# A change to a kernel

A Trainium2 kernel in Tile for eight cores. Each change is traced through the code before it is run; then its result is given, and at the end why.

## The inputs

From the reference program:

~~~python
kernel_name = 'mk_seq_postln_d1_jaxref_r8_bc137d'
~~~

The reference program's inputs, by name, type and shape, before any split over the cores:

~~~text
L0_attn_x: bfloat16 [4, 1024, 128]
L0_attn_W_in: bfloat16 [384, 128]
L0_attn_W_out: bfloat16 [128, 192]
L0_attn_conv_w: bfloat16 [192, 1, 3]
L0_attn_conv_b: bfloat16 [192]
L0_attn_dt_w: bfloat16 [192, 192]
L0_attn_dt_b: bfloat16 [192]
L0_attn_A: bfloat16 [192]
L0_attn_Dp: bfloat16 [192]
L0_ffn_gate_w: bfloat16 [8, 128]
L0_ffn_w1: bfloat16 [8, 128, 128]
L0_ffn_b1: bfloat16 [8, 128]
L0_ffn_w2: bfloat16 [8, 128, 128]
L0_ffn_b2: bfloat16 [8, 128]
L0_ffn_w3: bfloat16 [8, 128, 128]
L0_ffn_b3: bfloat16 [8, 128]
L0_ffn_sw1: bfloat16 [128, 128]
L0_ffn_sb1: bfloat16 [128]
L0_ffn_sw2: bfloat16 [128, 128]
L0_ffn_sb2: bfloat16 [128]
L0_ffn_sw3: bfloat16 [128, 128]
L0_ffn_sb3: bfloat16 [128]
~~~

## The kernel

This version passes the check below.

~~~python
import concourse.tile as tile
from concourse import mybir, bass
from concourse.libnrt import PhysicalAddress, get_fabric, logical_to_physical_core_id
BF = mybir.dt.bfloat16
F32 = mybir.dt.float32
ET = mybir.EngineType
OP = mybir.AluOpType
AF = mybir.ActivationFunctionType
AX = mybir.AxisListType
NARM = 128
def input_shard_spec():
    return {}
def _pa(arm, r):
    base = arm.logical - arm.logical % 8
    return PhysicalAddress.from_phys(
        logical_to_physical_core_id(base + r, arm.node_id_4), node_id=arm.node_id_4
    )
def _mask(a, b):
    return get_fabric().get_dma_mask(a.rid, int(a.se_id), b.rid, int(b.se_id))
def _first(m, n):
    return sum(1 << i for i in [i for i in range(16) if m >> i & 1][:n])
def kernel(tc, ins, outs):
    nc = tc.nc
    out = outs[0]
    I = {k.replace("L0_attn_", "").replace("L0_ffn_", ""): v for k, v in ins.items()}
    xf = I["x"][:, :, :].rearrange("b l d -> (b l) d")
    of = out[:, :, :].rearrange("b l d -> (b l) d")
    act = nc.scalar.activation
    mm = nc.tensor.matmul
    V = nc.vector
    G = nc.gpsimd
    with tc.tile_pool(name="sb", bufs=1) as sb, tc.tile_pool(name="wk", bufs=4) as wk, \
            tc.psum_pool(name="ps", bufs=1) as ps, \
            tc.manual_schedule(engines={ET.PE, ET.Activation, ET.DVE, ET.Pool, ET.SP}):
        nth = [0]
        def psum(tag, dt=F32, cols=512):
            if tag == "h3":
                nth[0] += 1
                tag = "h3" + "abc"[nth[0] % 3]
            return ps.tile([128, cols], dt, name="ps_" + tag, tag=tag, bufs=2 if tag in ("h1", "y") else 1)
        def T(shape, name, dt=BF):
            return sb.tile(shape, dt, name=name)
        xin = T([128, 2, 2, 128], "xin")
        xh = T([2, 128], "xh")
        allo = T([128, 8, 4, 128], "allo")
        car = T([128, 3], "car", F32)
        carr = T([128, 3], "carr", F32)
        cars = T([128, 2], "cars", F32)
        fold = T([128, 128], "fold", F32)
        shift = T([128, 128], "shift", F32)
        win = T([96, 4, 128], "win")
        cwb = T([128, 192, 3], "cwb")
        dtw = T([96, 2, 192], "dtw")
        wo = T([128, 192], "wo")
        vr = T([4, 192], "vr")
        vf = T([128, 2, 4], "vf", F32)
        bcol = T([128, 2, 9], "bcol")
        ge = T([8, 128], "ge")
        gec = T([8, 128], "gec")
        gw = T([128, 8], "gw")
        b2 = T([128, 128], "b2")
        w1 = T([128, 9, 128], "w1")
        w3 = T([128, 9, 128], "w3")
        w2r = T([128, 9, 128], "w2r")
        w2 = T([128, 9, 128], "w2")
        w2m = T([128, 9], "w2m", F32)
        b2r = T([128, 128], "b2r")
        b2m = T([128, 1], "b2m", F32)
        ident = T([128, 128], "ident")
        cen = T([128, 128], "cen")
        zz = T([128, 512], "zz")
        ct = T([128, 512], "ct")
        eps = T([128, 1], "eps", F32)
        def dummies(n, dep=None):
            p = psum("cb")
            for _ in range(n):
                mm(p[:], lhsT=zz[:, 0:128] if dep is None else dep, rhs=zz[:], start=True, stop=True)
        V.memset(xh[:], 0.0)
        G.dma_start(out=cwb[:], in_=I["conv_w"][:, :, :].rearrange("(a e) o k -> a (e o) k", a=1).to_broadcast([128, 192, 3]))
        for arm in tc.SwitchCoreId([ET.SP], n=NARM):
            r = arm.logical % 8
            nc.sync.dma_start(out=xin[:], in_=xf[r * 512:(r + 1) * 512, :].rearrange("(h p s) d -> p h s d", h=2, s=2))
            row = (r + 1) * 512 if r % 2 == 0 else r * 512 - 1
            dst = 1 if r % 2 == 0 else 0
            nc.sync.dma_start(out=xh[dst:dst + 1, :], in_=xf[row:row + 1, :])
        winr = I["W_in"][:, :].rearrange("(j p) d -> p j d", p=96)
        nc.scalar.preload_act_table(AF.Silu)
        nc.scalar.dma_start(out=win[:, 2:4, :], in_=winr[:, 2:4, :])
        nc.scalar.dma_start(out=win[:, 0:2, :], in_=winr[:, 0:2, :])
        V.memset(zz[:], 0.0)
        V.memset(ident[:], 1.0)
        dummies(4)
        G.affine_select(out=ident[:], in_=ident[:], compare_op=OP.is_equal, fill=0.0, base=0,
                        pattern=[[-1, 128]], channel_multiplier=1)
        for i, nm in enumerate(["conv_b", "dt_b", "A", "Dp"]):
            G.dma_start(out=vr[i:i + 1, :], in_=I[nm][:].rearrange("(o c) -> o c", o=1))
        conv_b, dt_b, Aw, Dp = (vf[:, :, i] for i in range(4))
        nc.sync.dma_start(out=dtw[:], in_=I["dt_w"][:, :].rearrange("(j p) c -> p j c", p=96))
        nc.sync.dma_start(out=wo[:], in_=I["W_out"][:, :])
        nc.sync.dma_start(out=ge[:], in_=I["gate_w"][:, :])
        V.memset(carr[:], 0.0)
        V.memset(eps[:], 1e-5)
        V.memset(b2r[:], 0.0)
        V.memset(ct[:], 1.0)
        wT = T([128, 4, 192], "wT")
        xT = T([128, 514], "xT")
        px = [psum(tag, BF, 1024) for tag in ("h3", "y")]
        for t in range(4):
            nc.tensor.transpose(px[t // 2][:, t % 2 * 128:(t % 2 + 1) * 128], xin[:, t // 2, t % 2, :], ident[:])
        pz = psum("h1", BF, 1024)
        for i in range(2, 4):
            nc.tensor.transpose(pz[:, (i - 2) * 96:(i - 1) * 96], win[:, i, :], ident[:96, :96])
        dummies(1)
        pw = psum("h3", BF, 1024)
        for i in range(2):
            nc.tensor.transpose(pw[:, i * 96:(i + 1) * 96], win[:, i, :], ident[:96, :96])
        nc.tensor.transpose(pw[:, 192:194], xh[:], ident[:2, :2])
        for h, copy in ((0, nc.scalar.copy), (1, nc.vector.tensor_copy)):
            copy(xT[:, 1 + 256 * h:257 + 256 * h].rearrange("d (p s) -> d s p", s=2),
                 px[h][:, 0:256].rearrange("d (s p) -> d s p", s=2))
        V.tensor_copy(out=wT[:, 3, :], in_=pz[:, 0:192])
        for k in (1, 0, 2):
            V.tensor_tensor(out=wT[:, k, :], in0=pw[:, 0:192], in1=cwb[:, :, k], op=OP.mult)
            if k == 1:
                for i in range(2):
                    V.tensor_copy(out=xT[:, 513 * i:513 * i + 1], in_=pw[:, 192 + i:193 + i])
        V.tensor_scalar(out=cen[:], in0=ident[:], scalar1=-1.0 / 128, scalar2=None, op0=OP.add)
        xc, sz, dt, ae, u, w, cs, q, y1, pp = (T([128, 768], nm) for nm in ("xc", "sz", "dt", "ae", "u", "w", "cs", "q", "y1", "pp"))
        dwT = T([128, 3, 192], "dwT")
        woT = T([128, 3, 136], "woT")
        woD = T([128, 3, 136], "woD")
        woC = T([128, 3, 136], "woC")
        G.memset(dwT[:, 1:3, :], 0.0)
        G.memset(woT[:, 1:3, :], 0.0)
        COL = [slice(0, 512), slice(512, 768)]
        J = [slice(0, 1), slice(1, 3)]
        LOW = [slice(0, 64), slice(64, 128)]
        def proj(p, j, ks):
            for k in ks:
                st = dict(start=(k == ks[0]), stop=(k == ks[-1]))
                lo = min(k, 2) if k < 3 else 1
                if j == 0:
                    mm(p[:], lhsT=wT[:, k, 0:128], rhs=xT[:, lo:lo + 512], **st)
                else:
                    for h in range(2):
                        mm(p[LOW[h], 0:256], lhsT=wT[:, k, 128:192], rhs=xT[:, lo + 256 * h:lo + 256 * h + 256], **st)
        for j in range(2):
            p = psum("h3")
            proj(p, j, (3,))
            act(sz[:, COL[j]], p[:, 0:512 - 256 * j], AF.Silu)
        pv = psum("cb", BF, 1024)
        nc.tensor.transpose(pv[:, 0:4], vr[:, 0:128], ident[:4, :4])
        for h in range(2):
            nc.tensor.transpose(pv[LOW[h], 4:8], vr[:, 128:192], ident[:4, :4])
        V.tensor_copy(out=vf[:], in_=pv[:, 0:8].rearrange("p (j i) -> p j i", i=4))
        for j in range(2):
            p = psum("h1")
            proj(p, j, (1, 0, 2))
            act(xc[:, COL[j]], p[:, 0:512 - 256 * j], AF.Silu, bias=conv_b[:, j:j + 1])
        pd = psum("cb", BF, 1024)
        for ej in range(2):
            nc.tensor.transpose(pd[:, ej * 96:(ej + 1) * 96], dtw[:, ej, 0:128], ident[:96, :96])
            for h in range(2):
                nc.tensor.transpose(pd[LOW[h], 192 + ej * 96:192 + (ej + 1) * 96], dtw[:, ej, 128:192], ident[:96, :96])
        def wo_times(p, rhs, n):
            mm(p[:, 0:n], lhsT=wo[:, 0:128], rhs=rhs, start=True, stop=True)
            for h in range(2):
                mm(p[LOW[h], n:2 * n], lhsT=wo[:, 128:192], rhs=rhs, start=True, stop=True)
        po = psum("y")
        wo_times(po, cen[:], 128)
        def parts(dst, src, n):
            V.tensor_copy(out=dst[:, 0], in_=src[:, 0:n])
            for h in range(2):
                V.tensor_copy(out=dst[LOW[h], 1 + h], in_=src[LOW[h], n:2 * n])
        parts(dwT, pd, 192)
        parts(woT[:, :, 0:128], po, 128)
        for i in range(2):
            G.tensor_tensor(out=fold[:, LOW[i]], in0=ident[:, 0:64], in1=ident[:, 64:128], op=OP.add)
        G.memset(shift[:, 0:64], 0.0)
        G.tensor_copy(out=shift[:, 64:128], in_=ident[:, 0:64])
        gst, gmv = T([8, 6], "gst", F32), T([8, 2], "gmv", F32)
        V.bn_stats(out=gst[:], in_=ge[:])
        V.bn_aggr(out=gmv[:], in_=gst[:])
        V.tensor_scalar(out=gec[:], in0=ge[:], scalar1=gmv[:, 0:1], scalar2=None, op0=OP.subtract)
        p = psum("h1")
        mm(p[:], lhsT=dwT[:, 0, 0:128], rhs=xc[:, 0:512], start=True, stop=False)
        for h in range(2):
            mm(p[:, 256 * h:256 * h + 256], lhsT=dwT[:, 1 + h, 0:128], rhs=xc[:, 512:768], start=False, stop=h == 1)
        act(dt[:, COL[0]], p[:], AF.Softplus, bias=dt_b[:, 0:1])
        p = psum("h1")
        for h in range(2):
            mm(p[LOW[h], 0:256], lhsT=dwT[:, 0, 128:192], rhs=xc[:, 256 * h:256 * h + 256], start=True, stop=False)
            mm(p[LOW[h], 0:256], lhsT=dwT[:, 1 + h, 128:192], rhs=xc[:, 512:768], start=False, stop=True)
        act(dt[:, COL[1]], p[:, 0:256], AF.Softplus, bias=dt_b[:, 1:2])
        nc.scalar.preload_act_table_set("natural_log_exp_and_others")
        pg = psum("y", BF, 1024)
        nc.tensor.transpose(pg[:, 0:8], gec[:], ident[:8, :8])
        V.tensor_copy(out=gw[:], in_=pg[:, 0:8])
        pg = psum("h3")
        wo_times(pg, gw[:], 8)
        parts(woT[:, :, 128:136], pg, 8)
        for t, nm in ((w2r, "w2"), (w1, "w1"), (w3, "w3")):
            nc.sync.dma_start(out=t[:, 8, :], in_=I["s" + nm][:, :])
            nc.sync.dma_start(out=t[:, 0:8, :], in_=I[nm][:, :, :].rearrange("e d f -> d e f"))
            if t is w2r:
                G.dma_start(out=b2r[0:8, :], in_=I["b2"][:, :])
                G.dma_start(out=b2r[8:9, :], in_=I["sb2"][:].rearrange("(o f) -> o f", o=1))
        for i, (a, s) in enumerate([("b1", "sb1"), ("b3", "sb3")]):
            G.dma_start(out=bcol[:, i, 0:8], in_=I[a][:, :].rearrange("e f -> f e"))
            G.dma_start(out=bcol[:, i, 8:9], in_=I[s][:].rearrange("(f o) -> f o", o=1))
        cc_cm = tc.collective(replica_groups=[list(range(8))], shared_outs=[carr[:], allo[:]], sems=5)
        cc = cc_cm.__enter__()
        rs = cc.sems[0]
        H = [slice(0, 256), slice(256, 512)]
        for j in range(2):
            G.tensor_tensor(out=pp[:, COL[j]], in0=xc[:, COL[j]], in1=sz[:, COL[j]], op=OP.mult)
            V.tensor_scalar(out=woD[:, J[j], :], in0=woT[:, J[j], :], scalar1=Dp[:, j:j + 1], scalar2=None, op0=OP.mult)
        vs = [psum(tag)[:, 0:128] for tag in ("y", "h3", "y", "h3")]
        lg = [psum("h1"), psum("h3")]
        def vo(t):
            return vs[t]
        def lgt(t):
            return lg[t // 2][:, t % 2 * 8:(t % 2 + 1) * 8]
        def out_proj(t, ch, wgt, stop=False, js=(0, 1)):
            h, o = t // 2, t % 2
            lw = [(ch[:, tok(t)], wgt[:, 0]), (ch[:, 512 + o:768:2], wgt[:, 1 + h])]
            for j in js:
                mm(vo(t), lhsT=lw[j][0], rhs=lw[j][1][:, 0:128], start=False, stop=stop and j == js[-1])
            for j in js:
                mm(lgt(t), lhsT=lw[j][0], rhs=lw[j][1][:, 128:136], start=False, stop=stop and j == js[-1] and t % 2 == 1)
        def tok(t, lo=0):
            return slice(lo + 256 * (t // 2) + t % 2, lo + 256 * (t // 2) + 256, 2)
        for t in range(4):
            mm(vo(t), lhsT=xT[:, tok(t, 1)], rhs=cen[:], start=True, stop=False)
            mm(lgt(t), lhsT=xT[:, tok(t, 1)], rhs=gw[:], start=(t % 2 == 0), stop=False)
        dummies(13)
        for t in range(4):
            out_proj(t, pp, woD)
        dummies(3)
        for j in range(2):
            act(ae[:, COL[j]], dt[:, COL[j]], AF.Exp, scale=Aw[:, j:j + 1])
            V.tensor_tensor(out=u[:, COL[j]], in0=xc[:, COL[j]], in1=dt[:, COL[j]], op=OP.mult)
        V.reduce_sum(out=w2m[:], in_=w2r[:], axis=AX.X)
        V.tensor_scalar(out=w2m[:], in0=w2m[:], scalar1=-1.0 / 128, scalar2=None, op0=OP.mult)
        def center(e):
            act(w2[:, e, :], w2r[:, e, :], AF.Identity, bias=w2m[:, e:e + 1])
        for e in range(5):
            center(e)
        H = [slice(0, 256), slice(256, 512), slice(512, 768)]
        for i in (0, 1, 2):
            V.scalar_tensor_tensor(out=w[:, H[i]], in0=u[:, H[i]], scalar=1.0, in1=ae[:, H[i]],
                                   op0=OP.mult, op1=OP.mult, accum_out=car[:, i:i + 1])
        for i in (0, 2):
            G.tensor_tensor(out=q[:, H[i]], in0=ae[:, H[i]], in1=sz[:, H[i]], op=OP.mult)
        for arm in tc.SwitchCoreId([ET.Pool], n=NARM):
            r = arm.logical % 8
            if r % 2 == 0:
                pa = _pa(arm, r ^ 1)
                cc.remote_dma(carr[:], car[:], remote_sem=rs, pid=pa.pnc, routing_id=pa.rid,
                              dma_engine_mask=_first(_mask(arm.pa, pa), 1))
        for arm in tc.SwitchCoreId([ET.Pool], n=NARM):
            if arm.logical % 2:
                cc.wait_inc(rs, 1, acquire=[carr[:]])
        G.tensor_tensor(out=cars[:, 0:1], in0=carr[:, 0:1], in1=carr[:, 1:2], op=OP.add)
        pcar = psum("cb")
        mm(pcar[:, 0:1], lhsT=shift[:], rhs=car[:, 2:3], start=True, stop=False)
        mm(pcar[:, 0:1], lhsT=fold[:], rhs=carr[:, 2:3], start=False, stop=True)
        G.tensor_tensor(out=q[:, H[1]], in0=ae[:, H[1]], in1=sz[:, H[1]], op=OP.mult)
        act(woC[:, J[0], :], woT[:, J[0], :], AF.Copy, scale=cars[:, 0:1])
        nc.scalar.copy(cars[:, 1:2], pcar[:, 0:1])
        act(woC[:, J[1], :], woT[:, J[1], :], AF.Copy, scale=cars[:, 1:2])
        for e in range(5, 9):
            G.tensor_scalar(out=w2[:, e, :], in0=w2r[:, e, :], scalar1=w2m[:, e:e + 1], scalar2=None, op0=OP.add)
        def scan(i):
            V.tensor_tensor_scan(out=cs[:, H[i]], data0=w[:, H[i]], data1=w[:, H[i]],
                                 initial=car[:, 0:1] if i == 1 else 0.0, op0=OP.add, op1=OP.bypass)
        def carried(h):
            for t in (2 * h, 2 * h + 1):
                out_proj(t, q, woC)
        class LN:
            def __init__(self, src, dst, nm, rstd=None):
                self.src, self.dst = [p[:, 0:128] for p in src], dst
                self.st = T([128, 2, 6], nm + "st", F32)
                self.mv = T([128, 2, 2], nm + "mv", F32)
                self.lv = T([128, 2], nm + "lv", F32)
                self.rstd = T([128, 2], nm + "rs", F32) if rstd is None else rstd
            def stats(self, on_act=(1,)):
                for t in range(2):
                    if t in on_act:
                        act(junk[:], self.src[t], AF.Square, scale=128 ** -0.5, accum_out=self.mv[:, t, 1:2])
                    else:
                        V.bn_stats(out=self.st[:, t, :], in_=self.src[t])
                        V.bn_aggr(out=self.mv[:, t, :], in_=self.st[:, t, :])
            def scales(self):
                act(self.lv[:], self.mv[:, :, 1], AF.Ln, bias=eps[:])
                act(self.rstd[:], self.lv[:], AF.Exp, scale=-0.5)
            def norm2(self, on_act=(1,)):
                for t in range(2):
                    if t in on_act:
                        act(self.dst[:, t, :], self.src[t], AF.Copy, scale=self.rstd[:, t:t + 1])
                    else:
                        V.tensor_scalar(out=self.dst[:, t, :], in0=self.src[t], scalar1=self.rstd[:, t:t + 1], scalar2=None,
                                        op0=OP.mult)
        junk = T([128, 128], "junk")
        x1 = T([128, 4, 128], "x1")
        rs4 = T([128, 4], "rs4", F32)
        x1T = T([128, 512], "x1T")
        L1 = [LN(vs[2 * h:2 * h + 2], x1[:, 2 * h:2 * h + 2], "a%d" % h, rs4[:, 2 * h:2 * h + 2]) for h in range(2)]
        def x1t(h):
            pt = psum("h1", BF, 1024)
            for t in range(2):
                nc.tensor.transpose(pt[:, t * 128:(t + 1) * 128], x1[:, 2 * h + t, :], ident[:])
            return pt
        yo = T([128, 4, 128], "yo")
        def send():
            for arm in tc.SwitchCoreId([ET.Pool], n=NARM):
                r = arm.logical % 8
                pa = _pa(arm, 0)
                def m(s):
                    k = _mask(_pa(arm, s), pa)
                    return k
                for h in range(2):
                    sl = slice(2 * h, 2 * h + 2)
                    if r != 0:
                        cc.remote_dma(allo[:, r, sl], yo[:, sl], remote_sem=cc.sems[1 + 2 * h + (r > 3)],
                                      pid=pa.pnc, routing_id=pa.rid, dma_engine_mask=m(r))
                    else:
                        for i, (lo, hi) in enumerate(((1, 4), (4, 8))):
                            cc.wait_inc(cc.sems[1 + 2 * h + i], sum(bin(m(s)).count("1") for s in range(lo, hi)),
                                        acquire=[allo[:, lo:hi, sl]])
        ofr = of[:, :].rearrange("(r h p s) d -> p r h s d", p=128, h=2, s=2)
        def store():
            for arm in tc.SwitchCoreId([ET.SP], n=NARM):
                if arm.logical % 8 == 0:
                    own = of[0:512, :].rearrange("(h p s) d -> p h s d", h=2, s=2)
                    yor = yo[:].rearrange("p (h s) d -> p h s d", h=2)
                    for h in range(2):
                        nc.sync.dma_start(out=own[:, h], in_=yor[:, h])
                        for lo, hi in ((1, 4), (4, 8)):
                            nc.sync.dma_start(out=ofr[:, lo:hi, h], in_=allo[:, lo:hi, 2 * h:2 * h + 2])
        bc = [128, 2, 8]
        mx, dl, ex, mk, cf = (T([128, 4, 8], nm, F32) for nm in ("mx", "dl", "ex", "mk", "cf"))
        sm, rsm = T([128, 4], "sm", F32), T([128, 4], "rsm", F32)
        c16 = T([128, 4, 8], "c16")
        def top(h):
            rr = lg[h][:, 0:16].rearrange("p (t e) -> p t e", e=8)
            hs = slice(2 * h, 2 * h + 2)
            for t in range(2):
                V.max(out=mx[:, 2 * h + t, :], in_=rr[:, t, :])
            V.tensor_tensor(out=dl[:, hs], in0=rr, in1=mx[:, hs, 0:1].to_broadcast(bc), op=OP.subtract)
        def top2(h):
            rr = lg[h][:, 0:16].rearrange("p (t e) -> p t e", e=8)
            hs = slice(2 * h, 2 * h + 2)
            V.tensor_tensor(out=mk[:, hs], in0=rr, in1=mx[:, hs, 1:2].to_broadcast(bc), op=OP.is_ge)
        def first(x):
            return x[:].rearrange("p (i f) -> p i f", f=256)[:, 0:3:2, :]
        scan(0)
        scan(2)
        carried(0)
        V.tensor_tensor(out=first(y1), in0=first(cs), in1=first(q), op=OP.mult)
        for t in (0, 1):
            out_proj(t, y1, woT, True)
        L1[0].stats((0, 1))
        L1[0].scales()
        carried(1)
        for t in (2, 3):
            out_proj(t, y1, woT, False, (1,))
        dummies(4)
        scan(1)
        L1[0].norm2((0, 1))
        V.tensor_tensor(out=y1[:, H[1]], in0=cs[:, H[1]], in1=q[:, H[1]], op=OP.mult)
        for t in (2, 3):
            out_proj(t, y1, woT, True, (0,))
        pt = x1t(0)
        top(0)
        top2(0)
        L1[1].stats()
        V.tensor_copy(out=x1T[:, H[0]], in_=pt[:, 0:256])
        L1[1].scales()
        top(1)
        dummies(1)
        H3ACT = (7,)
        P, S, g, cbs = {}, {}, {}, {}
        def p1(e, sl=slice(0, 512), tag="h1"):
            P.setdefault(e, [None, None])
            if P[e][0] is None:
                P[e][0] = psum(tag)
            mm(P[e][0][:, sl], lhsT=w1[:, e, :], rhs=x1T[:, sl], start=True, stop=True)
        def p3(e, sl=slice(0, 512)):
            P.setdefault(e, [None, None])
            if P[e][1] is None:
                P[e][1] = psum("h3")
            mm(P[e][1][:, sl], lhsT=w3[:, e, :], rhs=x1T[:, sl], start=True, stop=True)
        p1(0, H[0], "y")
        p3(0, H[0])
        p1(1, H[0])
        V.tensor_tensor(out=dl[:], in0=dl[:], in1=rs4[:].unsqueeze(2).to_broadcast([128, 4, 8]), op=OP.mult)
        L1[1].norm2()
        act(ex[:], dl[:], AF.Exp)
        nc.scalar.preload_act_table(AF.Silu)
        dummies(1)
        pt = x1t(1)
        p3(1, H[0])
        p3(2, H[0])
        top2(1)
        V.reduce_sum(out=sm[:], in_=ex[:], axis=AX.X)
        V.tensor_tensor(out=cf[:], in0=ex[:], in1=mk[:], op=OP.mult)
        V.reciprocal(out=rsm[:], in_=sm[:])
        V.tensor_tensor(out=c16[:], in0=cf[:], in1=rsm[:].unsqueeze(2).to_broadcast([128, 4, 8]), op=OP.mult)
        V.tensor_copy(out=x1T[:, H[1]], in_=pt[:, 0:256])
        V.reduce_sum(out=b2m[:], in_=b2r[:], axis=AX.X)
        G.tensor_scalar(out=b2m[:], in0=b2m[:], scalar1=-1.0 / 128, scalar2=None, op0=OP.mult)
        G.tensor_scalar(out=b2[:], in0=b2r[:], scalar1=b2m[:], scalar2=None, op0=OP.add)
        ys = []
        def yt(t):
            return ys[t]
        def residual(t, tag):
            ys.append(psum(tag)[:, 0:128])
            mm(yt(t), lhsT=x1T[:, t * 128:(t + 1) * 128], rhs=ident[:], start=True, stop=False)
        def bias2(t):
            mm(yt(t), lhsT=ct[:, t * 128:(t + 1) * 128], rhs=b2[:], start=False, stop=False)
        def issue_silu(e):
            S[e] = wk.tile([128, 512], BF, name="s1", tag="s1")
            act(S[e][:], P[e][0][:], AF.Silu, bias=bcol[:, 0, e:e + 1])
        def h3_act(e):
            h3 = wk.tile([128, 512], BF, name="h3e", tag="h3e")
            act(h3[:], P[e][1][:], AF.Identity, bias=bcol[:, 1, e:e + 1])
            P[e] = [P[e][0], h3, P[e][1]]
        def glu(e, sl=slice(0, 512)):
            if e not in g:
                g[e] = wk.tile([128, 512], BF, name="g", tag="g", bufs=9)
            if e in H3ACT:
                V.tensor_tensor(out=g[e][:, sl], in0=P[e][1][:, sl], in1=S[e][:, sl], op=OP.mult)
            else:
                V.scalar_tensor_tensor(out=g[e][:, sl], in0=P[e][1][:, sl], scalar=bcol[:, 1, e:e + 1], in1=S[e][:, sl],
                                       op0=OP.add, op1=OP.mult)
        gc = {}
        def scale(e, eng, sl=slice(0, 512)):
            if e not in gc:
                gc[e] = wk.tile([128, 512], BF, name="gc", tag="gc", bufs=8)
            eng.tensor_tensor(out=gc[e][:, sl], in0=g[e][:, sl], in1=cbs[e][:, sl], op=OP.mult)
        def down(e, tiles=range(4), stop=False):
            for t in tiles:
                mm(yt(t), lhsT=gc.get(e, g[e])[:, t * 128:(t + 1) * 128], rhs=w2[:, e, :], start=False, stop=stop)
        half = [slice(0, 256), slice(256, 512)]
        pc = psum("cb", BF, 1024)
        cbd = T([128, 6, 512], "cbd")
        def bcast(e, dst):
            for t in range(4):
                nc.tensor.transpose(dst[:, t * 128:(t + 1) * 128], c16[:, t, e:e + 1].to_broadcast([128, 128]), ident[:])
        bk = psum("y", BF, 1024)
        bcast(0, bk)
        V.tensor_copy(out=cbd[:, 0, :], in_=bk[:, 0:512])
        p1(0, H[1])
        issue_silu(0)
        for t in range(4):
            nc.tensor.transpose(pc[:8, t * 128:(t + 1) * 128], c16[:, t, :], ident[:])
        V.tensor_copy(out=ct[0:8, :], in_=pc[:8, 0:512])
        for e in (1, 2, 3, 5, 4):
            nc.sync.dma_start(out=cbd[:, e, :], in_=ct[e:e + 1, :].unsqueeze(1).to_broadcast([1, 128, 512]))
        for e in range(6):
            cbs[e] = cbd[:, e, :]
        p1(1, H[1])
        issue_silu(1)
        p3(0, H[1])
        glu(0)
        scale(0, G)
        p1(2)
        issue_silu(2)
        p3(1, H[1])
        bk = psum("cb", BF, 1024)
        for e in (6, 7):
            cbs[e] = bk[:, (e - 6) * 512:(e - 5) * 512]
        bcast(6, cbs[6])
        residual(0, "y")
        bias2(0)
        glu(1)
        scale(1, G)
        p1(3)
        issue_silu(3)
        p3(2, H[1])
        bcast(7, cbs[7])
        glu(2)
        p1(4)
        issue_silu(4)
        p3(3)
        glu(3)
        p1(5)
        issue_silu(5)
        p3(4)
        glu(4)
        residual(1, "y")
        bias2(1)
        for h in range(2):
            for e in (2, 3, 4):
                scale(e, G, half[h])
        p1(6)
        issue_silu(6)
        p3(5)
        glu(5)
        p1(7)
        issue_silu(7)
        p3(6)
        glu(6)
        p1(8)
        issue_silu(8)
        p3(7)
        h3_act(7)
        down(0, (0, 1))
        p3(8)
        down(1, (0, 1))
        nc.scalar.preload_act_table_set("natural_log_exp_and_others")
        for t in (2, 3):
            residual(t, "h1")
            bias2(t)
        down(0, (2, 3))
        down(1, (2, 3))
        A, B = (0, 1), (2, 3)
        scale(5, V, half[0])
        scale(6, V, half[0])
        glu(8, half[0])
        glu(7, half[0])
        scale(5, V, half[1])
        scale(7, V, half[0])
        scale(6, V, half[1])
        down(2, A)
        down(5, A)
        down(3, A)
        down(6, A)
        for t in A:
            down(4, (t,))
            down(8, (t,))
            down(7, (t,), True)
        L2 = [LN([yt(2 * h), yt(2 * h + 1)], yo[:, 2 * h:2 * h + 2], "b%d" % h) for h in range(2)]
        L2[0].stats()
        L2[0].scales()
        glu(7, half[1])
        down(2, B)
        down(5, B)
        down(6, B)
        down(3, B)
        down(4, B)
        glu(8, half[1])
        scale(7, V, half[1])
        for t in B:
            down(8, (t,))
            down(7, (t,), True)
        L2[0].norm2()
        L2[1].stats()
        L2[1].scales()
        L2[1].norm2()
        send()
        store()
        cc_cm.__exit__(None, None, None)
~~~

## The check

Each version is built for the chip and then run in the instruction-level simulator with its race detector on. The run must end, and the outputs must be finite and agree with the reference within bounds. A version can fail by a data race, a semaphore race, a deadlock, NaN or inf, wrong values, a read of memory that it has not written, or a refusal by the build. The simulator fills memory that was never written with NaN and refuses most reads of bytes that still belong to an earlier tile. Tile gives a tile its slot at its first write; tiles of one tag take their slots in the order in which the code first writes them, while other ready work may be reordered; a deadlock over slots is found when the kernel is built.

## Change 1, to the kernel above

~~~diff
--- before.py
+++ after.py
@@ -52,8 +52,8 @@
         cwb = T([128, 192, 3], "cwb")
         dtw = T([96, 2, 192], "dtw")
         wo = T([128, 192], "wo")
-        vr = T([4, 192], "vr")
-        vf = T([128, 2, 4], "vf", F32)
+        vr0, vr = T([1, 192], "vr0"), T([3, 192], "vr")
+        vf0, vf = T([128, 2], "vf0", F32), T([128, 2, 3], "vf", F32)
         bcol = T([128, 2, 9], "bcol")
         ge = T([8, 128], "ge")
         gec = T([8, 128], "gec")
@@ -76,6 +76,7 @@
             for _ in range(n):
                 mm(p[:], lhsT=zz[:, 0:128] if dep is None else dep, rhs=zz[:], start=True, stop=True)
         V.memset(xh[:], 0.0)
+        G.dma_start(out=vr0[:], in_=I["conv_b"][:].rearrange("(o c) -> o c", o=1))
         G.dma_start(out=cwb[:], in_=I["conv_w"][:, :, :].rearrange("(a e) o k -> a (e o) k", a=1).to_broadcast([128, 192, 3]))
         for arm in tc.SwitchCoreId([ET.SP], n=NARM):
             r = arm.logical % 8
@@ -85,23 +86,26 @@
             nc.sync.dma_start(out=xh[dst:dst + 1, :], in_=xf[row:row + 1, :])
         winr = I["W_in"][:, :].rearrange("(j p) d -> p j d", p=96)
         nc.scalar.preload_act_table(AF.Silu)
-        nc.scalar.dma_start(out=win[:, 2:4, :], in_=winr[:, 2:4, :])
-        nc.scalar.dma_start(out=win[:, 0:2, :], in_=winr[:, 0:2, :])
+        nc.scalar.dma_start(out=win[:], in_=winr)
         V.memset(zz[:], 0.0)
         V.memset(ident[:], 1.0)
         dummies(4)
         G.affine_select(out=ident[:], in_=ident[:], compare_op=OP.is_equal, fill=0.0, base=0,
                         pattern=[[-1, 128]], channel_multiplier=1)
-        for i, nm in enumerate(["conv_b", "dt_b", "A", "Dp"]):
+        for i, nm in enumerate(["dt_b", "A", "Dp"]):
             G.dma_start(out=vr[i:i + 1, :], in_=I[nm][:].rearrange("(o c) -> o c", o=1))
-        conv_b, dt_b, Aw, Dp = (vf[:, :, i] for i in range(4))
+        conv_b, dt_b, Aw, Dp = [vf0] + [vf[:, :, i] for i in range(3)]
         nc.sync.dma_start(out=dtw[:], in_=I["dt_w"][:, :].rearrange("(j p) c -> p j c", p=96))
         nc.sync.dma_start(out=wo[:], in_=I["W_out"][:, :])
         nc.sync.dma_start(out=ge[:], in_=I["gate_w"][:, :])
+        for t, nm in ((w2r, "w2"), (w1, "w1"), (w3, "w3")):
+            nc.sync.dma_start(out=t[:, 8, :], in_=I["s" + nm][:, :])
+            nc.sync.dma_start(out=t[:, 0:8, :], in_=I[nm][:, :, :].rearrange("e d f -> d e f"))
         V.memset(carr[:], 0.0)
         V.memset(eps[:], 1e-5)
         V.memset(b2r[:], 0.0)
         V.memset(ct[:], 1.0)
+        junk = T([128, 128], "junk")
         wT = T([128, 4, 192], "wT")
         xT = T([128, 514], "xT")
         px = [psum(tag, BF, 1024) for tag in ("h3", "y")]
@@ -148,15 +152,18 @@
             p = psum("h3")
             proj(p, j, (3,))
             act(sz[:, COL[j]], p[:, 0:512 - 256 * j], AF.Silu)
-        pv = psum("cb", BF, 1024)
-        nc.tensor.transpose(pv[:, 0:4], vr[:, 0:128], ident[:4, :4])
-        for h in range(2):
-            nc.tensor.transpose(pv[LOW[h], 4:8], vr[:, 128:192], ident[:4, :4])
-        V.tensor_copy(out=vf[:], in_=pv[:, 0:8].rearrange("p (j i) -> p j i", i=4))
+        def spread(dst, rows, n):
+            pv = psum("cb", BF, 1024)
+            nc.tensor.transpose(pv[:, 0:n], rows[:, 0:128], ident[:n, :n])
+            for h in range(2):
+                nc.tensor.transpose(pv[LOW[h], 4:4 + n], rows[:, 128:192], ident[:n, :n])
+            V.tensor_copy(out=dst, in_=pv[:, 0:8].rearrange("p (j i) -> p j i", i=4)[:, :, 0:n])
+        spread(vf0[:].unsqueeze(2), vr0, 1)
         for j in range(2):
             p = psum("h1")
             proj(p, j, (1, 0, 2))
             act(xc[:, COL[j]], p[:, 0:512 - 256 * j], AF.Silu, bias=conv_b[:, j:j + 1])
+        spread(vf[:], vr, 3)
         pd = psum("cb", BF, 1024)
         for ej in range(2):
             nc.tensor.transpose(pd[:, ej * 96:(ej + 1) * 96], dtw[:, ej, 0:128], ident[:96, :96])
@@ -178,6 +185,8 @@
             G.tensor_tensor(out=fold[:, LOW[i]], in0=ident[:, 0:64], in1=ident[:, 64:128], op=OP.add)
         G.memset(shift[:, 0:64], 0.0)
         G.tensor_copy(out=shift[:, 64:128], in_=ident[:, 0:64])
+        V.reduce_sum(out=w2m[:, 0:4], in_=w2r[:, 0:4, :], axis=AX.X)
+        V.tensor_scalar(out=w2m[:, 0:4], in0=w2m[:, 0:4], scalar1=-1.0 / 128, scalar2=None, op0=OP.mult)
         gst, gmv = T([8, 6], "gst", F32), T([8, 2], "gmv", F32)
         V.bn_stats(out=gst[:], in_=ge[:])
         V.bn_aggr(out=gmv[:], in_=gst[:])
@@ -199,12 +208,8 @@
         pg = psum("h3")
         wo_times(pg, gw[:], 8)
         parts(woT[:, :, 128:136], pg, 8)
-        for t, nm in ((w2r, "w2"), (w1, "w1"), (w3, "w3")):
-            nc.sync.dma_start(out=t[:, 8, :], in_=I["s" + nm][:, :])
-            nc.sync.dma_start(out=t[:, 0:8, :], in_=I[nm][:, :, :].rearrange("e d f -> d e f"))
-            if t is w2r:
-                G.dma_start(out=b2r[0:8, :], in_=I["b2"][:, :])
-                G.dma_start(out=b2r[8:9, :], in_=I["sb2"][:].rearrange("(o f) -> o f", o=1))
+        G.dma_start(out=b2r[0:8, :], in_=I["b2"][:, :])
+        G.dma_start(out=b2r[8:9, :], in_=I["sb2"][:].rearrange("(o f) -> o f", o=1))
         for i, (a, s) in enumerate([("b1", "sb1"), ("b3", "sb3")]):
             G.dma_start(out=bcol[:, i, 0:8], in_=I[a][:, :].rearrange("e f -> f e"))
             G.dma_start(out=bcol[:, i, 8:9], in_=I[s][:].rearrange("(f o) -> f o", o=1))
@@ -233,19 +238,15 @@
         for t in range(4):
             mm(vo(t), lhsT=xT[:, tok(t, 1)], rhs=cen[:], start=True, stop=False)
             mm(lgt(t), lhsT=xT[:, tok(t, 1)], rhs=gw[:], start=(t % 2 == 0), stop=False)
-        dummies(13)
+        dummies(2)
         for t in range(4):
             out_proj(t, pp, woD)
-        dummies(3)
+        dummies(8)
         for j in range(2):
             act(ae[:, COL[j]], dt[:, COL[j]], AF.Exp, scale=Aw[:, j:j + 1])
             V.tensor_tensor(out=u[:, COL[j]], in0=xc[:, COL[j]], in1=dt[:, COL[j]], op=OP.mult)
-        V.reduce_sum(out=w2m[:], in_=w2r[:], axis=AX.X)
-        V.tensor_scalar(out=w2m[:], in0=w2m[:], scalar1=-1.0 / 128, scalar2=None, op0=OP.mult)
-        def center(e):
-            act(w2[:, e, :], w2r[:, e, :], AF.Identity, bias=w2m[:, e:e + 1])
-        for e in range(5):
-            center(e)
+        for e in range(4, 9):
+            act(junk[:], w2r[:, e, :], AF.Copy, scale=-1.0 / 128, accum_out=w2m[:, e:e + 1])
         H = [slice(0, 256), slice(256, 512), slice(512, 768)]
         for i in (0, 1, 2):
             V.scalar_tensor_tensor(out=w[:, H[i]], in0=u[:, H[i]], scalar=1.0, in1=ae[:, H[i]],
@@ -269,7 +270,7 @@
         act(woC[:, J[0], :], woT[:, J[0], :], AF.Copy, scale=cars[:, 0:1])
         nc.scalar.copy(cars[:, 1:2], pcar[:, 0:1])
         act(woC[:, J[1], :], woT[:, J[1], :], AF.Copy, scale=cars[:, 1:2])
-        for e in range(5, 9):
+        for e in range(9):
             G.tensor_scalar(out=w2[:, e, :], in0=w2r[:, e, :], scalar1=w2m[:, e:e + 1], scalar2=None, op0=OP.add)
         def scan(i):
             V.tensor_tensor_scan(out=cs[:, H[i]], data0=w[:, H[i]], data1=w[:, H[i]],
@@ -301,7 +302,6 @@
                     else:
                         V.tensor_scalar(out=self.dst[:, t, :], in0=self.src[t], scalar1=self.rstd[:, t:t + 1], scalar2=None,
                                         op0=OP.mult)
-        junk = T([128, 128], "junk")
         x1 = T([128, 4, 128], "x1")
         rs4 = T([128, 4], "rs4", F32)
         x1T = T([128, 512], "x1T")
~~~

### Trace

1. Hunks, in order.
 - `vr` becomes `vr0` [1,192] plus `vr` [3,192]. `vf` becomes `vf0` [128,2] plus `vf` [128,2,3].
 - A gpsimd load of `conv_b` into `vr0` goes ahead of `cwb`.
 - Two `win` loads become one. The `vr` loop is three trips. `conv_b` is now `vf0`. The w2r/w1/w3 loads move up the SP queue. `junk` is made earlier.
 - `spread` replaces the single `pv` block and is called twice, tag "cb", columns 0:n and 4:4+n.
 - VectorE computes `w2m[:, 0:4]` early.
 - The b2r loads leave the moved loop and stay on gpsimd.
 - `dummies(13)`/`(3)` become `(2)`/`(8)`. ScalarE fills `w2m[:, 4:9]` by accumulator. `center` goes.
 - GpSimd centers all nine `w2` blocks instead of four.

2. Bias rows. Who writes `vr0` and `vr`? `vr0[:]` gets the 192 values of `conv_b` on its one partition. The loop runs i=0 (dt_b), 1 (A), 2 (Dp), writing partitions 0, 1, 2, which is all of `vr`. No unwritten row reaches a transpose.

3. `spread(vf0[:].unsqueeze(2), vr0, 1)`. The first transpose takes [1,128] with `ident[:1, :1]` and writes `pv[:, 0:1]`. The other two take [1,64] and write `pv[0:64, 4:5]` and `pv[64:128, 4:5]`. Question: does an odd bf16 count spoil anything? The Trainium skill's PSUM page says a 2-byte transpose writes two slots as one 4-byte word, and a last slot without a partner is paired with zero. Columns 0 and 4 start at bytes 0 and 8, both word-aligned, so the value lands in its own half and columns 1 and 5 at most become zero. The copy reads `pv[:, 0:8]` as [128,2,4], then `[:, :, 0:1]`, which is columns 0 and 4 only. Destination and source are both [128,2,1].

4. `spread(vf[:], vr, 3)`. Columns 0..2 and 4..6 are written; the padding zeros fall in columns 3 and 7. The copy reads 0:3 of each group of four, shape [128,2,3], equal to `vf`. Column 4 starts a new word, so the first transpose's zero in column 3 cannot touch it. Both partition halves of the second group are covered by `LOW[0]` and `LOW[1]`.

5. Names after the split. `[vf0] + [vf[:, :, i] for i in range(3)]` gives four entries in the order conv_b, dt_b, Aw, Dp, and i=0,1,2 match the loaded row order. `conv_b[:, j:j+1]` slices the tile to [128,1] fp32. The xc Silu reads only `vf0`, copied before it. The first reader of `dt_b` is the Softplus, and the first readers of `Dp` and `Aw` come later still; all follow the second `spread`.

6. Tag "cb", one slot. First writes, up to `pcar`, run: early dummies, `pv` for vf0, `pv` for vf, `pd`, then the later dummies, `pcar`. Could the second `pv` wait for something behind it? It needs the release of the first `pv`, that is VectorE's vf0 copy, which waits on the first three transposes and on VectorE's own earlier work. `pd` needs the vf copy, which waits on the second set. Between them PE runs `proj` into two "h1" slots; pz's slot is freed by the earlier wT copy, and the other "h1" slot is not held by later work. No edge points backward. The h3 rotation `nth` sees the same calls as before.

7. SP queue. Its order is now xin, xh, dtw, wo, ge, then six weight loads. w2r, w1 and w3 have no earlier writer or reader, so these loads wait for no compute on their own tiles. VectorE's early `reduce_sum(out=w2m[:, 0:4], in_=w2r[:, 0:4, :])` therefore waits on a load issued with no dependency on VectorE beyond the `xh` memset, VectorE's first instruction. Its shape is [128,4,128] to [128,4], fp32 out. The wait delays the gate statistics but cannot close a cycle.

8. `b2r`. `V.memset(b2r[:], 0.0)` precedes both gpsimd loads in the program. Partitions 9..127 keep zero, and the tracked write-after-write orders the loads behind the memset. The removed `if t is w2r` only placed them; no wait went with it.

9. `win`. One load out=`win[:]`, in=`winr`, both [96,4,128]. It covers slices 2:4 and 0:2 of the removed pair, so every `win[:, i, :]` transpose reads written bytes.

10. `w2m` in two parts. VectorE writes columns 0..3, then scales them in place by -1/128. ScalarE runs e=4..8: `act(junk[:], w2r[:, e, :], AF.Copy, scale=-1.0 / 128, accum_out=w2m[:, e:e + 1])`. Nine columns, no gap. Does the accumulator start from the unwritten NaN in `w2m`? The same form fills `self.mv[:, t, 1:2]`, which has no prior write and is used directly in `scales`, so the output replaces. The skill's ScalarE tables page says the accumulator adds the fp32 results along the free dimension, so column e becomes -mean with no bf16 rounding from `junk`. The sum of scaled terms already includes -1/128; the VectorE scaling is limited to 0:4, so nothing is scaled twice.

11. Function tables. The last preload before those five is natural_log_exp; Copy is a filler function in every set per the skill's ScalarE page. The Exp activations just before remain valid, and no set is displaced.

12. `junk` is created earlier under one name and the later definition is removed. Its writers are all ScalarE (five Copies, later Square); nobody reads it. Each `sb` tile is single-slot under a name of its own, so no bytes are shared.

13. GpSimd centering. e=0..8 computes w2r + w2m, fp32 [128,1] scalar, SBUF operands only. Removing `center` loses no write: e=0..4 are now in `range(9)`. GpSimd's reads depend on VectorE for e<4 and ScalarE for e≥4. Cycle check: ScalarE's five Copies stand before `woC`, which waits on `cars`; GpSimd writes `cars` before the centering. So ScalarE's Copies wait on w2r and on ScalarE's own earlier work, not on `cars`, then GpSimd's centering can proceed. `down` reads `w2` much later, with tracked dependencies.

14. Dummies. They write the whole "cb" bank with start and stop from `zz`, which is memset. Two and eight in place of thirteen and three change timing only; `pcar` then starts its own column with `start=True`. The vo/lgt groups are in other banks.

15. Cross-core part. No remote write, mask or `wait_inc` count changed. `V.memset(carr[:])` still precedes the collective's entry.

16. Space. New bytes are 384 for `vr0` and 8 for `vf0`, plus padding, while `junk` only moves; growth is small.

17. Weighing. No step leaves an open fault. The riskiest new access is the one- and three-column bf16 transposes, closed by the slice `[:, :, 0:n]` that reads only written columns. Second is the accumulator into fresh `w2m` columns, closed by the identical use for `mv`. The forecast is that the version should pass.

Verdict before the run: it passes the check (chance of passing: 88 in 100).

### Result

The version passed the check.

## Why change 1 passed

A near version read memory that it had not written, or went out of bounds:

~~~text
concourse.bass_interp.WorkerFailure: Worker process crashed during simulation: 1 (exit code 1), 2 (exit code 1), 3 (exit code 1), 4 (exit code 1), 5 (exit code 1), 6 (exit code 1), 7 (exit code 1), 8 (exit code 1)
Worker 1 raised RuntimeError: Attempt to read data for sbuf tensor w2r_128 (id: 29) accessed memory that's uninitialized
(The other workers' errors are in this exception's `raised`, and on stderr.)
~~~

From that version to this one:

~~~diff
--- before.py
+++ after.py
@@ -99,4 +99,7 @@
         nc.sync.dma_start(out=wo[:], in_=I["W_out"][:, :])
         nc.sync.dma_start(out=ge[:], in_=I["gate_w"][:, :])
+        for t, nm in ((w2r, "w2"), (w1, "w1"), (w3, "w3")):
+            nc.sync.dma_start(out=t[:, 8, :], in_=I["s" + nm][:, :])
+            nc.sync.dma_start(out=t[:, 0:8, :], in_=I[nm][:, :, :].rearrange("e d f -> d e f"))
         V.memset(carr[:], 0.0)
         V.memset(eps[:], 1e-5)
@@ -206,10 +209,6 @@
         wo_times(pg, gw[:], 8)
         parts(woT[:, :, 128:136], pg, 8)
-        for t, nm in ((w2r, "w2"), (w1, "w1"), (w3, "w3")):
-            nc.sync.dma_start(out=t[:, 8, :], in_=I["s" + nm][:, :])
-            nc.sync.dma_start(out=t[:, 0:8, :], in_=I[nm][:, :, :].rearrange("e d f -> d e f"))
-            if t is w2r:
-                G.dma_start(out=b2r[0:8, :], in_=I["b2"][:, :])
-                G.dma_start(out=b2r[8:9, :], in_=I["sb2"][:].rearrange("(o f) -> o f", o=1))
+        G.dma_start(out=b2r[0:8, :], in_=I["b2"][:, :])
+        G.dma_start(out=b2r[8:9, :], in_=I["sb2"][:].rearrange("(o f) -> o f", o=1))
         for i, (a, s) in enumerate([("b1", "sb1"), ("b3", "sb3")]):
             G.dma_start(out=bcol[:, i, 0:8], in_=I[a][:, :].rearrange("e f -> f e"))
~~~

The change adds an early reader of `w2r`: `V.reduce_sum(out=w2m[:, 0:4], in_=w2r[:, 0:4, :], axis=AX.X)`, placed ahead of the gate statistics. In the near version the loop that fills `w2r` still stood after `parts(woT[:, :, 128:136], pg, 8)`, later in program order than that read. Tile derives dependencies from the order in which the code makes accesses. A read traced before its only write has nothing to wait for, and the later load is ordered behind the read instead. The message names exactly this: a read of sbuf tensor `w2r_128` "accessed memory that's uninitialized". It names no instruction, but the `reduce_sum` is the only `w2r` reader in the code that stands before the old loop, and the other readers follow it there too, so the `reduce_sum` is the read that failed.

This version puts `for t, nm in ((w2r, "w2"), (w1, "w1"), (w3, "w3"))` right after the `ge` load, so `nc.sync.dma_start(out=t[:, 0:8, :], ...)` covers columns 0 to 3 before the `reduce_sum` is traced, and the read waits for the load. The `b2r` loads remain after `V.memset(b2r[:], 0.0)`. The deciding rule, dependencies following program order of accesses, is Tile's; the code gives the order and the message shows the consequence.

On a chip. No chip run of this version is shown, and a pass in the simulator leaves that open.

The trace in hindsight. The forecast was right. Step 7 decided it: `reduce_sum` "therefore waits on a load issued with no dependency on VectorE", with the load now earlier in the code. It did not say that the old place would have left the read without a writer, and step 17 ranked the odd-count transposes as the riskiest access; the near version's failure shows that the moved load was the place to name. Step 16 is incomplete: "384 for `vr0` and 8 for `vf0`" omits that `vf` shrinks from 32 to 24 bytes per partition, so the pair's fp32 payload stays 32. The pass settles, for the simulator, the transposes of steps 3 and 4 and the fresh accumulator columns of step 10.

To carry over. When a Tile change adds an earlier read of a loaded buffer, check that the load also stands before that read in program order, because a read traced ahead of its only write gets no wait.
